# A change to a kernel

A Trainium2 kernel in raw Bass. Each change is traced through the code before it is run; then its result is given, and at the end why.

## The inputs

From the reference program:

~~~python
kernel_name = 'mk_xattn_ffn_d2_seqx_r4_24dd04'
~~~

The reference program's inputs, by name, type and shape:

~~~text
x: float32 [16, 256, 256]
ctx_1024: float32 [16, 120, 256]
fside_BxSxS2_0: float32 [16, 256, 120]
mask_BxS2_bf1: bool [16, 120]
L0_xattn_Wq: float32 [1024, 256]
L0_xattn_Wkv: float32 [2048, 256]
L0_xattn_Wout: float32 [256, 1024]
L0_xattn_b_out: float32 [256]
L0_ffn_Wg: float32 [8, 256]
L0_ffn_W1: float32 [8, 512, 256]
L0_ffn_W2: float32 [8, 256, 512]
L0_ffn_W3: float32 [8, 512, 256]
L1_xattn_Wq: float32 [256, 256]
L1_xattn_bq: float32 [256]
L1_xattn_Wk: float32 [256, 256]
L1_xattn_bk: float32 [256]
L1_xattn_Wv: float32 [256, 256]
L1_xattn_bv: float32 [256]
L1_xattn_beta_risk: float32 []
L1_xattn_beta_prio: float32 []
L1_xattn_beta_impl: float32 []
L1_ffn_weight: float32 [256, 256]
L1_ffn_aux_weight1: float32 [256, 256]
L1_ffn_aux_weight2: float32 [256, 256]
L1_ffn_bias: float32 [256]
~~~

## The kernel

This version passes the check below. Parts that the changes do not touch are left out, as marked.

~~~python
import itertools
from collections import namedtuple
from contextlib import ExitStack
import concourse.bass as bass
from concourse import mybir
ALU = mybir.AluOpType
ACT = mybir.ActivationFunctionType
AX = mybir.AxisListType
F32 = mybir.dt.float32
F32R = mybir.dt.float32r
I32 = mybir.dt.int32
U32 = mybir.dt.uint32
# ... lines 13 to 15 left out
P = 128
B, S, D = 16, 256, 256
J = 120
H, DH = 16, 64
INNER = H * DH
TT = S // P
KD = D // P
MI = INNER // P
GROUPS = 4
HG = H // GROUPS
NT = B * TT
E, CAP, HID = 8, 512, 512
QT = CAP // P
# ... lines 29 to 48 left out
class Batch4:
# ... lines 50 to 55 left out
    def real(self):
        return not isinstance(self.n, int) or 0 <= self.n < B
    def at_least(self, n):
        return not isinstance(self.n, int) or self.n >= n
def pipeline(eng, body):
    for n in range(-1, 4):
        body(Batch(0, n))
    with eng.Fori(2, (B - 2) // 2) as i:
        for c in range(2):
# ... lines 65 to 71 stand in the diff
        def ps(name):
            return ctx.enter_context(nc.psum_tensor("ap_" + name, [P, 512], F32))
        def sem(name):
            return ctx.enter_context(nc.semaphore("a_" + name))
# ... lines 76 to 86 left out
        xres = [sb(f"xres{n}", [P, TT, D]) for n in range(2)]
# ... lines 88 to 90 left out
        mask8 = sb("mask8", [P, B * J], U8)
        bias = sb("bias", [P, B, J], BF16)
        xt = [sb(f"xt{n}", [P, KD, S]) for n in range(2)]
        xth = [sb(f"xth{n}", [P, KD, S], F32R) for n in range(2)]
        xtl = [sb(f"xtl{n}", [P, KD, S], F32R) for n in range(2)]
        qt = [sb(f"qt{n}", [P, MI, S]) for n in range(2)]
# ... lines 97 to 99 left out
        negmax = [sb(f"negmax{n}", [P, 2, TT * 2]) for n in range(2)]
        den = [sb(f"den{n}", [P, 2, TT * 2]) for n in range(2)]
        rden = [sb(f"rden{n}", [P, 2, TT * 2]) for n in range(2)]
        pt = [sb(f"pt{n}", [J, 2, 2, S]) for n in range(2)]
# ... lines 104 to 110 stand in the diff
        var = [sb(f"var{n}", [P, TT]) for n in range(2)]
        rstd_x = [sb(f"rstd_b{n}", [P, TT]) for n in range(2)]
        rstd_x1 = [sb(f"rstd_second{n}", [P, TT]) for n in range(2)]
        sim_ps = [ps("sim0"), ps("sim1")]
        t_ps = [ps("t0"), ps("t1")]
# ... lines 116 to 134 left out
        x1_done, xn1_done = sem("x1_done"), sem("xn1_done")
        kinds = ("v", "k", "q", "y", "x1t", "gate")
        made = {k: sem("made_" + k) for k in kinds}
        xres_ready = sem("xres_ready")
        out = {k: x1_done if k == "y" else sem("out_" + k) for k in kinds}
        xt_hi, xt_lo = sem("xt_hi"), sem("xt_lo")
        sim_done, biased, maxed, shifted = sem("sim_done"), sem("biased"), sem("maxed"), sem("shifted")
        exped, summed, inverted, normed = sem("exped"), sem("summed"), sem("inverted"), sem("normed")
        pt_made, pt_out = sem("pt_made"), sem("pt_out")
# ... lines 144 to 150 stand in the diff
        xn1_out = xn1_dram.rearrange("(b t p) c -> b p t c", p=P, t=TT)
        JOBS = ([[("k", 0, 2), ("k", 0, 3), ("q", 1, 0)],
                 [("q", 1, 1), ("q", 1, 2), ("x1t", -2, 0)],
                 [("y", -1, 0), ("v", 1, 0)],
                 [("q", 1, 3), ("v", 1, 1), ("gate", -2, 0)]],
                [[("q", 1, 0), ("q", 1, 1)],
                 [("q", 1, 2), ("q", 1, 3), ("x1t", -2, 0)],
                 [("y", -1, 0), ("k", 1, 0)],
                 [("k", 1, 1), ("v", 1, 0), ("v", 1, 1), ("gate", -2, 0)]])
        PARTS = {"v": 2, "k": 2, "q": 4, "y": 1, "x1t": 1, "gate": 1}
        flat = [(par, g, n) for par in range(2) for g in range(GROUPS) for n in range(len(JOBS[par][g]))]
# ... lines 162 to 167 left out
        def before_last(beta, g, n):
            for at in range(flat.index((beta.par, g, n)) - 2, -2 * len(flat), -2):
                par, g0, n0 = flat[at % len(flat)]
                kind, rel, part = JOBS[par][g0][n0]
                b = beta.shift(2 * (at // len(flat)) + par - beta.par + rel)
                if b.real() and not (kind == "y" and final(b)):
                    return kind, b, part
# ... lines 175 to 180 stand in the diff
            return isinstance(b.n, int) and b.n == B - 2
        def output_at(b, bank, t):
            return sim_ps[t][:, 0:D] if final(b) else bank[:, t * D:(t + 1) * D]
        def columns(name):
            n = int(name[1])
            return slice(512 * n, 512 * n + 512) if name[0] == "v" else slice(256 * n, 256 * n + 256)
# ... lines 187 to 198 left out
        def groups(beta, g):
            late = (beta.shift(-1), g + 2) if g < 2 else (beta, g - 2)
# ... lines 201 to 205 left out
        def _(sp):
# ... lines 207 to 216 left out
            def load_context(b):
                if b.at_least(2):
                    sp.wait_ge(ctx_lo, b.turn)
                sp.dma_start(ctxt[:, :, :, :], io["ctxp"][b.turn]).then_inc(ctx_in, 16)
            def load_piece(name):
                src = {"q": io["wqt"], "k": io["wkt"], "v": io["wvt"], "o": io["wot"]}[name[0]]
                src = src[:, 4 * int(name[1]):4 * int(name[1]) + 4, :] if name[0] == "o" else src[:, int(name[1])]
                if name[0] == "o":
                    sp.wait_ge(wv_lo, int(name[1]) + 1)
# ... lines 226 to 232 stand in the diff
                load_piece(name)
            load_context(Batch(0, 0))
            load_piece("k0")
# ... lines 236 to 240 left out
            sp.dma_start(mask8[:, :], io["mask"].rearrange("(a b) j -> a (b j)", a=1).to_broadcast([P, B * J])).then_inc(mask_in, 16)
# ... lines 242 to 244 left out
            sp.dma_start(bout[:, :], io["bout"].rearrange("(a c) -> a c", a=1).to_broadcast([P, D])).then_inc(small_in, 16)
            sp.dma_start(wgt[:, :, :], io["wgt"]).then_inc(small_in, 16)
            load_piece("o0")
            load_piece("o1")
            def block_of(beta):
                c = beta.shift(2)
                if c.real() and c.at_least(2):
                    load_x(c)
                    load_rows(c)
                    if c.par == 0:
# ... lines 255 to 261 stand in the diff
                if beta.shift(1).real():
                    load_residual(beta.shift(1))
# ... lines 264 to 270 stand in the diff
                (lh, ll), (rh, rl) = lhs, rhs
                nc.tensor.matmul(out_ap, lh, rh, start=start, stop=False)
                nc.tensor.matmul(out_ap, lh, rl, start=False, stop=False)
# ... lines 274 to 277 left out
            for n in range(4):
                pe.wait_ge(w_in[PIECES[n]], 16)
                for k in range(KD):
                    last = nc.tensor.matmul((t_ps + pv_ps)[n][:, 0:256], average[:, :],
                                            raw(PIECES[n])[:, k, :], start=k == 0, stop=k == KD - 1)
                last.then_inc(mean_made, 1)
            def output(b, bank, first, last_group, tiles=range(TT)):
                pe.wait_ge(o_hi, nth(b, last_group))
                pe.wait_ge(o_lo, nth(b, last_group))
                for t in tiles:
                    rows = slice(t * P, (t + 1) * P)
                    for m in range(2 * first, 2 * last_group):
                        last = mm3(output_at(b, bank, t), (oth[:, m, rows], otl[:, m, rows]),
                                   (wo[0][:, m, :], wo[1][:, m, :]), m == 0, m == MI - 1)
                return last
            def job(beta, g, n):
                kind, rel, part = JOBS[beta.par][g][n]
                b = beta.shift(rel)
                if not b.real():
# ... lines 297 to 303 stand in the diff
                if not b.at_least(1) and kind == "v":
                    pe.wait_ge(wv_lo, part + 1)
                if kind == "v":
                    if part == 0:
                        pe.wait_ge(ctx_lo, b.turn + 1)
                    for k in range(KD):
                        cols = slice(part * 512, part * 512 + 512)
                        last = mm3(bank[0:J, :], (ctxh[:, k, p, :], ctxl[:, k, p, :]),
                                   (wv[0][:, k, cols], wv[1][:, k, cols]), k == 0, k == KD - 1)
                elif kind == "k":
                    if part == 0:
                        pe.wait_ge(ctx_lo, b.turn + 1)
                    for m in range(2):
                        mi = 2 * part + m
                        cols = slice(mi * P, mi * P + P)
                        for k in range(KD):
                            last = mm3(bank[:, m * 2 * J:(m + 1) * 2 * J], (wk[0][:, k, cols], wk[1][:, k, cols]),
                                       (ctxh[:, k, :, :].rearrange("p a j -> p (a j)"), ctxl[:, k, :, :].rearrange("p a j -> p (a j)")),
                                       k == 0, k == KD - 1)
                elif kind == "q":
                    if part == 0:
                        pe.wait_ge(xt_lo, b.n + 1)
                    for m in range(2):
                        mi = 2 * part + m
                        cols = slice(mi * P, mi * P + P)
                        for k in range(KD):
                            last = mm3(bank[:, m * S:(m + 1) * S], (wq[0][:, k, cols], wq[1][:, k, cols]),
                                       (xth[p][:, k, :], xtl[p][:, k, :]), k == 0, k == KD - 1)
                elif kind == "y":
                    if not b.at_least(1):
# ... lines 334 to 351 stand in the diff
                last.then_inc(made[kind], 1)
            def sim(b, g):
                pe.wait_ge(out["k"], 2 * (b.n - b.par) + g + 1)
# ... lines 355 to 358 left out
                for t in range(TT):
                    for hh in range(2):
                        for odd in range(2):
                            m, rows = 2 * g + hh, slice(DH * odd, DH * odd + DH)
                            at = (t * 2 + hh) * J
                            last = nc.tensor.matmul(sim_ps[odd][:, at:at + J], qt[b.par][rows, m, t * P:(t + 1) * P],
                                                    kt[rows, m, b.par, :], start=True, stop=True)
# ... lines 366 to 380 left out
            def values(b, g):
# ... lines 382 to 389 left out
                for hh in range(2):
                    for odd in range(2):
                        h = HG * g + 2 * hh + odd
                        last = nc.tensor.matmul(pv_ps[g % 2][DH * odd:DH * odd + DH, hh * S:(hh + 1) * S],
                                                v[b.par][:, h * DH:h * DH + DH], pt[g % 2][:, odd, hh, :],
                                                start=True, stop=True)
                last.then_inc(pv_done, 1)
            def last_batch(beta, g):
                bank = job_bank(beta, 2, 0)
# ... lines 399 to 405 stand in the diff
                    values(beta.shift(-1), 3)
                elif g == 2:
                    sim(beta, 2)
                    output(beta.shift(-1), bank, 2, 3, range(1))
                    transposes(beta, 0)
                    output(beta.shift(-1), bank, 3, 4, range(1))
# ... lines 412 to 418 left out
            def block_of(beta):
                for g in range(GROUPS):
# ... lines 421 to 454 left out
        def _(act):
            def lead(name):
# ... lines 457 to 460 left out
                nc.scalar.copy(piece(name, 0), raw(name)).then_inc(w_hi, 1)
            def lead_x(b):
                act.wait_ge(xt_in[b.par], 16 * (b.turn + 1))
                if b.at_least(2):
                    act.wait_ge(made["q"], 4 * (b.n - 1))
                nc.scalar.copy(xth[b.par][:, :, :], xt[b.par][:, :, :]).then_inc(xt_hi, 1)
            def lead_context(b):
                act.wait_ge(ctx_in, 16 * (b.turn + 1))
                if b.at_least(2):
                    act.wait_ge(made["v"], 2 * b.n)
                    act.wait_ge(made["k"], 2 * b.n)
                nc.scalar.copy(ctxh[:, :, :, :], ctxt[:, :, :, :]).then_inc(ctx_hi, 1)
# ... lines 473 to 478 left out
            def job(beta, g, n):
                kind, rel, part = JOBS[beta.par][g][n]
                b = beta.shift(rel)
# ... lines 482 to 488 stand in the diff
                    nc.scalar.copy(v[p][:, part * 512:part * 512 + 512], bank[0:J, :]).then_inc(out["v"], 1)
                elif kind == "k":
                    if b.at_least(2):
                        act.wait_ge(sim_done, 2 * nth(b.shift(-1), part) + 2)
                    nc.scalar.copy(kt[:, 2 * part:2 * part + 2, :, :].rearrange("p a b j -> p (a b j)"),
                                   bank[:, 0:4 * J]).then_inc(out["k"], 1)
                elif kind == "q":
                    if part == 0 and b.at_least(2):
                        act.wait_ge(sim_done, 2 * nth(b.shift(-2), GROUPS))
                    nc.scalar.copy(qt[p][:, 2 * part:2 * part + 2, :].rearrange("p a b -> p (a b)"),
                                   bank[:, :]).then_inc(out["q"], 1)
# ... lines 500 to 506 stand in the diff
                    act.wait_ge(pt_made, 2 * n + odd + 1)
                    if odd == 0 and (b.at_least(1) or g >= 2):
                        act.wait_ge(pv_done, n - 1)
                    nc.scalar.copy(pt[g % 2][:, odd, :, :].rearrange("p a b -> p (a b)"),
                                   t_ps[odd][0:J, :]).then_inc(pt_out, 1)
# ... lines 512 to 518 stand in the diff
                n = nth(b, g)
                if g == 0 and odd == 0:
                    act.wait_ge(rstd_done[0], b.n + 1)
                act.wait_ge(shifted, 2 * n + odd + 1)
# ... lines 523 to 526 left out
            def block_of(beta):
                for g in range(GROUPS):
# ... lines 529 to 560 left out
        def _(pool):
            pool.memset(average[:, :], 1.0 / D).then_inc(consts_set, 1)
            pool.memset(neghalf[:, :], -0.5).then_inc(consts_set, 1)
            pool.memset(ident[:, :], 0.0).then_inc(consts_set, 1)
# ... lines 565 to 578 left out
            def shift(b, g):
                n = nth(b, g)
                for odd in range(2):
                    pool.wait_ge(maxed, 2 * n + odd + 1)
                    ap = prob[g % 4][:, odd, :, :]
                    nc.gpsimd.tensor_tensor(ap, ap, negmax[g % 2][:, odd, :].unsqueeze(2).to_broadcast([P, TT * 2, J]),
                                            ALU.add).then_inc(shifted, 1)
# ... lines 586 to 592 left out
            def add_output_bias(b):
# ... lines 594 to 596 left out
                nc.gpsimd.tensor_tensor(xres[b.par][:, :, :], xres[b.par][:, :, :],
                                        bout[:, :].unsqueeze(1).to_broadcast([P, TT, D]), ALU.add).then_inc(xres_ready, 1)
# ... lines 599 to 624 left out
        def _(dve):
            def lower(out_ap, whole, hi, signal):
                return nc.vector.tensor_tensor(out_ap, whole, hi.bitcast(F32), ALU.subtract).then_inc(signal, 1)
            def statistics(which, b, src):
# ... lines 629 to 637 left out
                if which == 0:
                    if b.at_least(1):
                        dve.wait_ge(rstd_done[0], b.n)
                    nc.vector.tensor_scalar(var[0][:, :], mv[0][:, :, 1], float(DH), DH * EPS, ALU.mult, ALU.add).then_inc(var_done[0], 1)
                else:
                    nc.vector.tensor_scalar(var[1][:, :], mv[1][:, :, 1], EPS, None, ALU.add).then_inc(var_done[1], 1)
# ... lines 644 to 664 left out
            for j in range(3):
                nc.vector.memset(steps[:, 15, j:j + 1], 2 * j + 2).then_inc(steps_set, 1)
            nc.vector.memset(steps[:, 16, :], 1).then_inc(steps_set, 1)
            nc.vector.memset(steps[:, 17, :], 0).then_inc(steps_set, 1)
            dve.wait_ge(steps_set, 5)
            nc.vector.tensor_scalar(steps[:, 14, :], steps[:, 15, :], 2, None, ALU.logical_shift_left).then_inc(steps_set, 1)
            dve.wait_ge(steps_set, 6)
            nc.vector.tensor_scalar(steps[:, 12:14, :], steps[:, 14:16, :], 4, None, ALU.logical_shift_left).then_inc(steps_set, 1)
            dve.wait_ge(steps_set, 7)
            nc.vector.tensor_scalar(steps[:, 8:12, :], steps[:, 12:16, :], 8, None, ALU.logical_shift_left).then_inc(steps_set, 1)
            dve.wait_ge(steps_set, 8)
            nc.vector.tensor_scalar(steps[:, 1:8, :], steps[:, 9:16, :], 16, None, ALU.logical_shift_left).then_inc(steps_set, 1)
# ... lines 677 to 693 left out
            nc.vector.tensor_scalar(bias[:, :, :].rearrange("p b j -> p (b j)"), mask8[:, :], -NEG, NEG,
                                    ALU.mult, ALU.add).then_inc(bias_set, 1)
# ... lines 696 to 698 left out
            def job(beta, g, n):
                kind, rel, part = JOBS[beta.par][g][n]
                b = beta.shift(rel)
                if not b.real() or kind not in ("y", "gate"):
# ... lines 703 to 721 stand in the diff
                    dve.wait_ge(rstd_done[1], b.n + 1)
                    for t in range(TT):
                        last = nc.vector.tensor_scalar(scores[:, :, bass.ds(TT * b.n + t, 1)].rearrange("p e t -> p (e t)"),
                                                       bank[:, t * E:(t + 1) * E], rstd_x1[p][:, t:t + 1], None, ALU.mult)
                    last.then_inc(out["gate"], 1)
            def add_bias(b, g):
# ... lines 728 to 730 left out
                for odd in range(2):
# ... lines 732 to 734 left out
                    nc.vector.tensor_tensor(prob[g % 4][:, odd, :, :], sim_ps[odd][:, 0:4 * J].rearrange("p (a j) -> p a j", j=J),
                                            bias[:, bass.ds(b.n, 1), :].to_broadcast([P, 4, J]), ALU.add).then_inc(biased, 1)
# ... lines 737 to 744 left out
            def sums(b, g):
# ... lines 746 to 749 left out
                nc.vector.tensor_reduce(den[g % 2][:, :, :], prob[g % 4][:, :, :, :], AX.X, ALU.add).then_inc(summed, 1)
# ... lines 751 to 757 left out
            def last_batch(beta, g):
# ... lines 759 to 767 left out
                else:
# ... lines 769 to 776 left out
                    dve.wait_ge(xn1_stored[beta.shift(-1).par], 16 * beta.shift(-1).turn)
            def block_of(beta):
                for g in range(GROUPS):
# ... lines 780 to 786 left out
                    before = (b.shift(-1), GROUPS - 1) if g == 0 else (b, g - 1)
# ... lines 788 to 813 left out
                        rest_x(beta.shift(2))
                    if g == 3 and d.real():
                        if d.at_least(2):
# ... lines 817 to 823 stand in the diff
    RING = 4
    ROUNDS = 17
    FIRST = float(NT * P // 2)
    with ExitStack() as ctx:
        def sb(name, shape, dt=F32):
            return ctx.enter_context(nc.sbuf_tensor("r_" + name, shape, dt))
        def ps(name):
            return ctx.enter_context(nc.psum_tensor("rp_" + name, [P, 512], F32))
        def sem(name):
            return ctx.enter_context(nc.semaphore("r_" + name))
# ... lines 834 to 836 left out
        before = sb("before", [P, P], BF16)
# ... lines 838 to 854 left out
        gsum, count = sb("gsum", [P, E]), sb("count", [P, E])
# ... lines 856 to 898 left out
        ranked, onehot, gathered, found_set, spread, slots_set = late.ranked, late.onehot, late.gathered, late.found_set, late.spread, late.slots_set
        first_gathered = late.first_gathered
        folded, fold_read, bc_set = sem("folded"), sem("fold_read"), sem("bc_set")
# ... lines 902 to 908 stand in the diff
            names += [f"v{2 * i}", f"v{2 * i + 1}", f"k{i}", f"w{i}"]
        shares = [(name, n) for name in names for n in range(SHARES[name[0]])]
        ends = list(itertools.accumulate(THREES))
        FILL = [[(name, None) for name in (EARLY[n] if n < len(EARLY) else ())] + shares[ends[n] - THREES[n]:ends[n]] for n in range(len(THREES))]
        block = ctx.enter_context(nc.Block())
        @block.sync
        def _(sp):
            def load_context(i):
                if i >= 2:
                    sp.wait_ge(ctx_lo, i - 1)
                sp.dma_start(ctxt[i % 2][:, :, :, :], io["ctxp"][i]).then_inc(ctx_in[i % 2], 16)
            sp.dma_start(wq_n[:, :, :], io["wq1"]).then_inc(fold_in[0], 16)
            sp.dma_start(wk_n[:, :, :], io["wk1"]).then_inc(fold_in[0], 16)
            sp.dma_start(bq[:, :], io["bq"]).then_inc(small_in, 16)
            sp.dma_start(bk[:, :], io["bk"]).then_inc(small_in, 16)
            sp.dma_start(wv_t[:, :, :], io["wv1t"]).then_inc(wv_in, 16)
            load_context(0)
            sp.dma_start(w_t[:, :, :], io["ffwt"]).then_inc(fold_in[1], 16)
            sp.dma_start(a1_n[:, :, :], io["ffa1"]).then_inc(fold_in[1], 16)
            load_context(1)
            sp.dma_start(a2_n[:, :, :], io["ffa2"]).then_inc(a2_in, 16)
            for n in range(2):
                sp.dma_start(wraw[n][:, :, :], io["we"][n]).then_inc(expert_in, 16)
# ... lines 932 to 935 left out
        def _(pool):
            pool.memset(blocks[:, :], 1.0).then_inc(consts, 1)
            pool.wait_ge(consts, 1)
            pool.affine_select(out=blocks[:, :].rearrange("p (e t) -> p e t", e=E), in_=blocks[:, :].rearrange("p (e t) -> p e t", e=E),
                               compare_op=ALU.is_ge, fill=0.0, base=0, pattern=[[-16, E], [0, 16]], channel_multiplier=1).then_inc(consts, 1)
            pool.wait_ge(consts, 2)
            pool.affine_select(out=blocks[:, :].rearrange("p (e t) -> p e t", e=E), in_=blocks[:, :].rearrange("p (e t) -> p e t", e=E),
                               compare_op=ALU.is_ge, fill=0.0, base=15, pattern=[[16, E], [0, 16]], channel_multiplier=-1).then_inc(consts, 1)
# ... lines 944 to 961 left out
            pool.memset(before[:, :], -1.0).then_inc(consts, 1)
# ... lines 963 to 975 left out
            pool.memset(late.A[:, 3, :, :], 0.0).then_inc(consts, 1)
# ... lines 977 to 1012 left out
            beside(16)
            lower_context(6)
            beside(ROUNDS)
# ... lines 1016 to 1021 stand in the diff
                                        in_offset=bass.IndirectOffsetOnAxis(ap=slots[:, 0, q:q + 1], axis=0)).then_inc(first_gathered, 16)
        @block.tensor
        def _(pe):
# ... lines 1025 to 1097 left out
            def spread_peaks():
                pe.wait_ge(max_set, 1)
                nc.tensor.matmul(v_ps[1][:, 0:P], peak[:, 0:1].to_broadcast([P, P]), ident[:, :], start=True, stop=True).then_inc(max_all, 1)
            def fill(n):
                for name, part in FILL[n]:
                    if name == "peak":
                        spread_peaks()
                    elif name == "warm":
                        for _ in range(5):
                            nc.tensor.matmul(m_ps[:, 0:P], ident[:, :], ident[:, :], start=True, stop=True)
                    elif name[:7] == "columns":
                        fold_columns(int(name[7]))
                    elif name[:4] == "fold":
                        fold_squares(int(name[4]), [int(name[5])])
                    else:
                        {"k": second_keys, "w": second_bias, "v": second_values}[name[0]](int(name[1:]), part)
# ... lines 1114 to 1134 left out
            for n in range(ROUNDS):
                tally(n)
                fill(n)
            pe.wait_ge(limits_set, 1)
            nc.tensor.transpose(fold_ps[:, 0:P], limits[:, :].bitcast(F32), ident[:, :]).then_inc(limits_turned, 1)
            fill(ROUNDS)
# ... lines 1141 to 1144 left out
            nc.tensor.matmul(cnt_ps[0][:, :], before[:, :], split[:, :, :, :].rearrange("p e s t -> p (e s t)"),
                             start=True, stop=True).then_inc(counted, 1)
            fill(ROUNDS + 1)
            one_hots(0, fold_ps)
            pe.wait_ge(quarter_set, 5)
            pe.wait_ge(fold_read, 3)
# ... lines 1151 to 1157 stand in the diff
        @block.scalar
        def _(act):
            def lead(out_ap, whole):
                nc.scalar.copy(out_ap, whole).then_inc(weight_hi, 1)
            def lead_context(i):
# ... lines 1163 to 1167 left out
                nc.scalar.copy(ctxh[i % RING][:, :, :, :], ctxt[i % 2][:, :, :, :]).then_inc(ctx_hi, 1)
            def lead_expert(part):
                if part == 0:
                    act.wait_ge(expert_in, 32)
                e, w, cols = part // 4, part // 2 % 2, slice((part % 2) * HID, (part % 2 + 1) * HID)
                nc.scalar.copy(up_h[e][:, w, cols], wraw[e][:, w, cols]).then_inc(expert_hi, 1)
# ... lines 1174 to 1196 left out
            def read_values(b):
                act.wait_ge(v_made, b + 1)
                nc.scalar.copy(values[:, b, :], v_ps[b % 2][0:J, 0:D]).then_inc(v_read, 1)
            def read_ffn():
                act.wait_ge(folded, 4)
                nc.scalar.copy(ffn_w[:, :, :].rearrange("p a b -> p (a b)"), square_ps[2][:, :]).then_inc(fold_read, 1)
            def read(n):
                for name, part in FILL[n]:
                    if name == "fold21":
                        read_ffn()
                    elif part == SHARES.get(name[0], 0) - 1:
                        {"k": read_keys, "w": read_bias, "v": read_values}[name[0]](int(name[1:]))
            act.wait_ge(quarter_set, 1)
            for n in range(4):
                rows = slice(32 * n, 32 * n + 32)
                nc.scalar.copy(quarter[rows, 96:128], ident[rows, rows]).then_inc(quarter_set, 1)
# ... lines 1213 to 1220 left out
            nc.scalar.copy(bqb[:, :, :], bq[:, :].unsqueeze(2).to_broadcast([P, KD, P])).then_inc(bc_set, 1)
# ... lines 1222 to 1229 left out
            nc.scalar.copy(w2b[:, :, :], column_ps[:, 2:4].unsqueeze(2).to_broadcast([P, KD, P])).then_inc(bc_set, 1)
            nc.scalar.copy(u_mean[:, :], column_ps[:, 5:6]).then_inc(u_set, 1)
# ... lines 1232 to 1249 left out
            read(12)
            read(13)
            lead_context(5)
            read(14)
            lead_context(6)
            read(15)
            lead_context(7)
            read(16)
            lead_expert(4)
            read(17)
            act.wait_ge(grown_set, 1)
            nc.scalar.activation(grown[:, :, :], grown[:, :, :], ACT.Exp).then_inc(grown_set, 1)
            read(18)
            for part in (5, 6, 7):
                lead_expert(part)
            read(19)
        @block.vector
        def _(dve):
            V = nc.vector
            done = [0]
            def then(ins):
                done[0] += 1
# ... lines 1272 to 1288 left out
            V.tensor_tensor(cand[:, :], flipped[:, :].to_broadcast([P, 3]), steps[:, 1, :], ALU.bitwise_xor).then_inc(cand_set, 1)
            def two_bits(n, thresholds):
                t = slice(0, thresholds)
                reach(n, thresholds)
                V.tensor_tensor(pre[:, t], cand[:, t], flips[:, n, t], ALU.bitwise_xor).then_inc(pre_set, 1)
                if n == 2:
                    V.tensor_reduce(peak[:, :], turned[:, :], AX.X, ALU.max).then_inc(max_set, 1)
                if n == 6:
                    dve.wait_ge(max_all, 1)
                    V.tensor_reduce(expert_max[:, :], v_ps[1][:, 0:P].rearrange("p (e r) -> p e r", e=E), AX.X, ALU.max).then_inc(max_set, 1)
# ... lines 1299 to 1308 left out
            dve.wait_ge(cand_set, ROUNDS + 1)
# ... lines 1310 to 1315 left out
            V.tensor_tensor(split[:, :, 0, :], scores[:, :, :], least, ALU.is_gt).then_inc(split_set, 1)
            V.tensor_tensor(split[:, :, 1, :], scores[:, :, :], least, ALU.is_equal).then_inc(split_set, 1)
            flat = "p e s t -> p (e s t)"
            dve.wait_ge(consts, VALUES)
            dve.wait_ge(counted, ROUNDS + 1)
            then(V.tensor_tensor_scan(running[:, :, :, :].rearrange(flat), keep[:, :, :, :].rearrange(flat), cnt_ps[1][:, :],
                                      0.0, ALU.mult, ALU.add))
            dve.wait_ge(counted, ROUNDS + 2)
# ... lines 1324 to 1346 left out
            def read_slots(n, bank):
                lo, hi = OF[n]
                dve.wait_ge(spread, n + 1)
                V.tensor_scalar(slots[:, lo:hi, :], bank[:, 0:QT * (hi - lo)].rearrange("p (e q) -> p e q", q=QT), FIRST, None,
                                ALU.add).then_inc(slots_set, 1)
# ... lines 1352 to 1367 left out
            V.tensor_reduce(gsum[:, :], grown[:, :, :], AX.X, ALU.add).then_inc(grown_sum, 1)
# ... lines 1369 to 1383 left out
def second_layer(nc, io, ctx, x2_dram, out_dram, ident, second, small, sems, homes, banks, ended):
    _, keys_m, keys_bias, values, ffn_w, _ = second
    SC = D ** -0.5
    def sb(name, shape, dt=F32):
        return ctx.enter_context(nc.sbuf_tensor("l_" + name, shape, dt))
# ... lines 1389 to 1392 left out
    def sem(name):
        return sems[SECOND_SEMAPHORES.index(name)]
# ... lines 1395 to 1438 left out
    def second_sync(sp):
# ... lines 1440 to 1467 left out
        for n in range(2):
            sp.wait_ge(stored[n], 16 * (B // 2))
    def second_tensor(pe):
        def transposes(which, b):
# ... lines 1472 to 1477 left out
            rows = (x2, x3)[which][b.c % 4]
# ... lines 1479 to 1483 left out
        def scores(b):
# ... lines 1485 to 1530 left out
    def second_scalar(act):
# ... lines 1532 to 1538 left out
        def xt_copy(which, b):
# ... lines 1540 to 1542 left out
            nc.scalar.copy(xt[which][:, :, :].rearrange(flat), xt_ps[which][:, :]).then_inc(xt_out[which], 1)
# ... lines 1544 to 1551 left out
        def pt_copy(b):
# ... lines 1553 to 1555 left out
            nc.scalar.copy(pt[:, :], pt_ps[0:J, 0:S]).then_inc(pt_out, 1)
# ... lines 1557 to 1573 left out
    def second_gpsimd(pool):
# ... lines 1575 to 1577 left out
        def rsqrt(n):
            rows = slice(int(not n.real()), 1 + int(n.shift(-3).real()))
            pool.wait_ge(mv_done, n.n + 1)
            nc.gpsimd.tensor_tensor(var[:, rows, :], mv[n.c % 2][:, rows, :, 1], eps[:, rows, :], ALU.add).then_inc(var_done, 1)
            pool.wait_ge(var_done, n.n + 1)
            nc.gpsimd.tensor_tensor(rstd[n.c % 4][:, rows, :], var[:, rows, :], neghalf[:, rows, :], ALU.pow).then_inc(rstd_done, 1)
        def add_keys(b):
            pool.wait_ge(sided_a, b.n + 1)
            nc.gpsimd.tensor_tensor(sided[b.c % 2][:, :, :], sided[b.c % 2][:, :, :],
                                    keys_bias[:, bass.ds(b.n, 1), :].to_broadcast([P, TT, J]), ALU.add).then_inc(sided_b, 1)
# ... lines 1588 to 1682 left out
def experts_and_second_layer(nc, io, x1_dram, xn1_dram, out_dram, ident, expert_max, expert_inv, weights, slots, xg, second, small, late):
# ... lines 1684 to 1687 left out
    with ExitStack() as ctx:
        def sb(name, shape, dt=F32):
            return ctx.enter_context(nc.sbuf_tensor("e_" + name, shape, dt))
        def ps(name):
            return ctx.enter_context(nc.psum_tensor("ep_" + name, [P, 512], F32))
        def sem(name):
            return ctx.enter_context(nc.semaphore("e_" + name))
# ... lines 1695 to 1706 left out
        t_ps = [ps("t0"), ps("t1")]
# ... lines 1708 to 1732 left out
        def _(sp):
            sp.dma_start(wg[:, :, :].rearrange("p e c -> p (e c)"), io["wg"].rearrange("(a e) c -> a (e c)", a=1).to_broadcast([P, E * D])).then_inc(small_in, 16)
            sp.dma_start(betas[:, :], io["betas"].unsqueeze(0).to_broadcast([P, 3])).then_inc(second_small_in, 16)
            sp.dma_start(bias_w[:, :], io["ffb"].unsqueeze(0).to_broadcast([P, D])).then_inc(second_small_in, 16)
            sp.dma_start(value_bias[:, :], io["bv"].rearrange("(a c) -> a c", a=1).to_broadcast([J, D])).then_inc(second_small_in, 16)
            def load(i, c):
                sp.dma_start(wraw[c][:, :, :], io["we"][2 * i + c]).then_inc(w_in[c], 16)
# ... lines 1740 to 1745 left out
        def _(pool):
            def gather(i, c):
                e = 2 * i + c
                if e == 5:
                    pool.wait_ge(late.slots_set, 3)
                for q in range(QT):
                    pool.indirect_dma_start(out=xg[c][:, q, :], out_offset=None, in_=xn1_dram,
                                            in_offset=bass.IndirectOffsetOnAxis(ap=slots[:, e, q:q + 1], axis=0)).then_inc(x_in[c], 16)
            def scatter(e):
# ... lines 1755 to 1758 left out
                for q in range(QT):
# ... lines 1760 to 1763 left out
                    pool.indirect_dma_start(out=x1_dram, out_offset=bass.IndirectOffsetOnAxis(ap=slots[:, e, q:q + 1], axis=0),
                                            in_=y[c][:, q, :], in_offset=None, compute_op=ALU.add).then_inc(added[c], 16)
# ... lines 1766 to 1790 left out
        def _(pe):
# ... lines 1792 to 1796 left out
            def turn(i, c):
                e = 2 * i + c
                if isinstance(e, int) and e == 0:
                    pe.wait_ge(late.first_gathered, 16 * QT)
# ... lines 1801 to 1827 left out
            def down(e, c):
# ... lines 1829 to 1832 left out
                if isinstance(e, int) and e == 0:
                    pe.wait_ge(late.slots_set, 3)
                for q in range(QT):
                    if not (isinstance(e, int) and e == 0) and q % 2 == 0:
                        pe.wait_ge(y_done, 2 * e - 1 + q // 2)
                    for m in range(HT):
                        rows, cols = slice(q * P, (q + 1) * P), slice(m * D, (m + 1) * D)
# ... lines 1840 to 1844 left out
            def late_one_hots():
                pe.wait_ge(late.onehot, 3)
# ... lines 1847 to 1849 left out
                last.then_inc(late.gathered, 1)
            def late_spread():
                pe.wait_ge(late.found_set, 3)
# ... lines 1853 to 1855 left out
                last.then_inc(late.spread, 1)
# ... lines 1857 to 1890 left out
        def _(act):
            def leading(i, c):
                e = 2 * i + c
                for k in range(KD):
# ... lines 1895 to 1897 left out
                    nc.scalar.copy(xgh[:, k, :], t_ps[k][:, :]).then_inc(t_hi, 1)
# ... lines 1899 to 1913 left out
            def body(i, c):
                e = 2 * i + c
                there = not (isinstance(i, int) and i == E // 2 - 1 and c == 1)
                for m in range(HT):
# ... lines 1918 to 1923 left out
                    if m == 0:
                        nc.scalar.copy(down_h[c][:, :], wraw[c][:, 2, :]).then_inc(down_hi, 1)
                    if m in (1, 2) and there and not (isinstance(e, int) and e == 0):
                        if m == 1:
                            act.wait_ge(w_in[1 - c], 16 * (i + c))
                        nc.scalar.copy(up_h[1 - c][:, m - 1, :], wraw[1 - c][:, m - 1, :]).then_inc(up_hi, 1)
# ... lines 1930 to 1932 left out
                    nc.scalar.copy(hh[c][:, m, :], hid[m % 2][:, :]).then_inc(h_hi, 1)
# ... lines 1934 to 1948 left out
        def _(dve):
            V = nc.vector
            V.tensor_scalar(negmax[:, :], expert_max[:, :], -1.0, None, ALU.mult).then_inc(signs, 1)
            V.tensor_scalar(halfinv[:, :], expert_inv[:, :], 0.5, None, ALU.mult).then_inc(signs, 1)
            def score(i, c):
                e = 2 * i + c
                if isinstance(e, int) and e == 0:
                    dve.wait_ge(late.first_gathered, 16 * QT)
# ... lines 1957 to 1966 left out
            def rest(i, c):
                e = 2 * i + c
                for k in range(KD):
                    dve.wait_ge(t_hi, 2 * e + (k + 1))
                    V.tensor_tensor(xgl[:, k, :], t_ps[k][:, :], xgh[:, k, :].bitcast(F32), ALU.subtract).then_inc(t_lo, 1)
# ... lines 1972 to 1974 left out
            def late_own_blocks():
                dve.wait_ge(late.gathered, 3)
                V.tensor_tensor(late.found[:, :, :], y_ps[0][:, 0:48].rearrange("p (e b) -> p e b", e=3), late.own[:, 0:3, :],
                                ALU.mult).then_inc(late.found_set, 1)
            def late_slots():
                dve.wait_ge(late.spread, 3)
                V.tensor_scalar(slots[:, 5:, :], y_ps[1][:, 0:3 * QT].rearrange("p (e q) -> p e q", q=QT), float(NT * P // 2), None,
                                ALU.add).then_inc(late.slots_set, 1)
            rest(0, 0)
            def body(i, c):
# ... lines 1985 to 1991 left out
                for m in range(HT):
                    dve.wait_ge(tanh_done, HT * e + (m + 1))
                    V.scalar_tensor_tensor(out=hid[m % 2][:, :], in0=hid[m % 2][:, :], scalar=1.0, in1=u_ps[m % 2][:, :],
                                           op0=ALU.add, op1=ALU.mult).then_inc(gated_done, 1)
# ... lines 1996 to 2021 left out
            V.tensor_tensor(coef[:, :], betas[:, 0:1], betas[:, 1:2], ALU.add).then_inc(betas_added, 1)
# ... lines 2023 to 2032 left out
def layout(inputs):
# ... lines 2034 to 2036 left out
    ctx = a["ctx_1024"].transpose(0, 2, 1).reshape(B, KD, P, J).transpose(0, 2, 1, 3)
# ... lines 2038 to 2049 left out
def program(nc, io, out_dram):
    x1_dram = nc.dram_tensor("x1", [B * S, D], F32, kind="Internal").ap()
    xn1_dram = nc.dram_tensor("xn1", [B * S, D], F32, kind="Internal").ap()
    with ExitStack() as ctx:
        def sb(name, shape, dt=F32):
            return ctx.enter_context(nc.sbuf_tensor(name, shape, dt))
# ... lines 2056 to 2062 stand in the diff
                  sb("second_values", [J, B, D]), sb("second_ffn", [P, KD, D]), sb("second_value_bias", [J, D]))
        with ExitStack() as of_experts:
            def ring(name, shape, dt):
                return [of_experts.enter_context(nc.sbuf_tensor(f"{name}{n}", shape, dt)) for n in range(2)]
            weights = (ring("expert_raw", [P, 3, KD * HID], F32), ring("expert_up_hi", [P, 2, KD * HID], F32R),
                       ring("expert_up_lo", [P, 2, KD * HID], F32R), ring("expert_down_hi", [P, KD * HID], F32R),
                       ring("expert_down_lo", [P, KD * HID], F32R))
            slots = of_experts.enter_context(nc.sbuf_tensor("slots", [P, E, QT], U32))
            xg = ring("tokens", [P, QT, D], F32)
            def kept(name, shape, dt):
                return of_experts.enter_context(nc.sbuf_tensor("late_" + name, shape, dt))
            late = Late(kept("low", [P, E, NT], F16), kept("high", [P, E, NT], F16), kept("values_of", [P, 32, NT], F16),
# ... lines 2075 to 2081 stand in the diff
    import concourse.bacc as bacc
    from concourse.bass_utils import run_bass_kernel_spmd
    nc = bacc.Bacc("TRN2", target_bir_lowering=False, num_devices=1)
    arrays, io = {}, {}
    for name, a in layout(inputs).items():
        a = np.ascontiguousarray(a)
        arrays[f"in_{name}"] = a
        io[name] = nc.dram_tensor(f"in_{name}", a.shape, mybir.dt.from_np(a.dtype), kind="ExternalInput").ap()
    out_dram = nc.dram_tensor("out", [B, S, D], F32, kind="ExternalOutput").ap()
    program(nc, io, out_dram)
    result = run_bass_kernel_spmd(nc, [arrays], core_ids=[0])
    return result.results[0]["out"]
~~~

## The check

Each version is built for the chip and then run in the instruction-level simulator with its race detector on. The run must end, and the outputs must be finite and agree with the reference within bounds. A version can fail by a data race, a semaphore race, a deadlock, NaN or inf, wrong values, a read of memory that it has not written, or a refusal by the build. The simulator fills memory that was never written with NaN and refuses most reads of bytes that still belong to an earlier tile.

## Change 1, to the kernel above

~~~diff
--- before.py
+++ after.py
@@ -65,7 +65,7 @@
             body(Batch(i, c))
     for n in range(B - 2, B + 2):
         body(Batch(0, n))
-def first_attention(nc, io, x1_dram, xn1_dram, ident, scores, steps, flips):
+def first_attention(nc, io, x1_dram, xn1_dram, ident, scores, steps, flips, last_rows, last_rows_stored):
     with ExitStack() as ctx:
         def sb(name, shape, dt=F32):
             return ctx.enter_context(nc.sbuf_tensor("a_" + name, shape, dt))
@@ -104,7 +104,7 @@
         oth = sb("oth", [P, MI, S], F32R)
         otl = sb("otl", [P, MI, S], F32R)
         x1 = [sb(f"x1{n}", [P, TT, D]) for n in range(2)]
-        xn1 = [sb(f"xn1{n}", [P, TT, D]) for n in range(2)]
+        xn1 = [sb("xn1", [P, TT, D]), last_rows]
         x1t = sb("x1t", [P, KD, S])
         bn = [sb(f"bn{n}", [P, TT, 6]) for n in range(2)]
         mv = [sb(f"mv{n}", [P, TT, 2]) for n in range(2)]
@@ -144,7 +144,7 @@
         pv_done, o_hi, o_lo = sem("pv_done"), sem("o_hi"), sem("o_lo")
         x1_stored = [sem(f"x1_stored{n}") for n in range(2)]
         steps_set = sem("steps_set")
-        xn1_stored = [sem(f"xn1_stored{n}") for n in range(2)]
+        xn1_stored = [sem("xn1_stored"), last_rows_stored]
         x_dram = io["x"].rearrange("b (t p) c -> b p t c", p=P)
         xt_dram = io["xt"]
         x1_out = x1_dram.rearrange("(b t p) c -> b p t c", p=P, t=TT)
@@ -175,6 +175,8 @@
             return None
         def count(kind, b, part):
             return PARTS[kind] * b.n + part + 1
+        def released(kind, b, part):
+            return TT * (b.n + 1) if kind in ("y", "x1t") else count(kind, b, part)
         def final(b):
             return isinstance(b.n, int) and b.n == B - 1
         def next_to_last(b):
@@ -226,7 +228,7 @@
                 sp.dma_start(raw(name), src).then_inc(w_in[name], 16)
             def load_residual(b):
                 if b.at_least(2):
-                    sp.wait_ge(x1_done, b.n - 1)
+                    sp.wait_ge(x1_done, TT * (b.n - 1))
                 sp.dma_start(xres[b.par][:, :, :], x_dram[b.n]).then_inc(xres_in[b.par], 16)
             load_x(Batch(0, 0))
             for name in ("q0", "q1", "q2", "q3"):
@@ -255,7 +257,7 @@
                         load_context(c)
                 b = beta.shift(-2)
                 if b.real():
-                    sp.wait_ge(x1_done, b.n + 1)
+                    sp.wait_ge(x1_done, TT * (b.n + 1))
                     sp.dma_start(x1_out[b.n], x1[b.par][:, :, :]).then_inc(x1_stored[b.par], 16)
                     sp.wait_ge(xn1_done, b.n + 1)
                     sp.dma_start(xn1_out[b.n], xn1[b.par][:, :, :]).then_inc(xn1_stored[b.par], 16)
@@ -264,7 +266,7 @@
             pipeline(sp, block_of)
             for n in range(2):
                 sp.wait_ge(x1_stored[n], 16 * (B // 2))
-                sp.wait_ge(xn1_stored[n], 16 * (B // 2))
+            sp.wait_ge(xn1_stored[0], 16 * (B // 2))
         @block.tensor
         def _(pe):
             def mm3(out_ap, lhs, rhs, start, stop):
@@ -297,7 +299,7 @@
                     return
                 before = before_last(beta, g, n)
                 if before:
-                    pe.wait_ge(out[before[0]], count(*before))
+                    pe.wait_ge(out[before[0]], released(*before))
                 bank, p = job_bank(beta, g, n), b.par
                 if not b.at_least(1) and kind in "qk":
                     pe.wait_ge(w_lo, PIECES.index(f"{kind}{part}") + 1)
@@ -334,18 +336,25 @@
                         pe.wait_ge(w_lo, len(PIECES) - 2)
                     if final(b):
                         output(b, bank, 2, 3)
-                    last = output(b, bank, 3 if final(b) else 0, GROUPS, range(1, TT) if next_to_last(b) else range(TT))
+                    if final(b):
+                        for t in range(TT):
+                            output(b, bank, 3, GROUPS, range(t, t + 1)).then_inc(made["y"], 1)
+                        return
+                    output(b, bank, 0, GROUPS, range(1, TT) if next_to_last(b) else range(TT)).then_inc(made["y"], TT)
+                    return
                 elif kind == "x1t":
-                    pe.wait_ge(x1_done, b.n + 1)
                     for t in range(TT):
+                        pe.wait_ge(x1_done, TT * b.n + t + 1 if final(b) else TT * (b.n + 1))
                         for k in range(KD):
-                            last = nc.tensor.transpose(bank[:, k * S + t * P:k * S + (t + 1) * P],
+                            last = nc.tensor.transpose((t_ps[t] if final(b) else bank)[:, k * S + t * P:k * S + (t + 1) * P],
                                                        x1[p][:, t, k * P:(k + 1) * P], ident[:, :])
+                        last.then_inc(made["x1t"], 1)
+                    return
                 else:
-                    pe.wait_ge(out["x1t"], b.n + 1)
                     if not b.at_least(1):
                         pe.wait_ge(centred, 5)
                     for t in range(TT):
+                        pe.wait_ge(out["x1t"], TT * b.n + t + 1 if final(b) else TT * (b.n + 1))
                         for k in range(KD):
                             last = nc.tensor.matmul(bank[:, t * E:(t + 1) * E], x1t[:, k, t * P:(t + 1) * P],
                                                     wgt[:, k, :], start=k == 0, stop=k == KD - 1)
@@ -399,7 +408,7 @@
                 if g == 1:
                     sim(beta, 1)
                     before = before_last(beta, 2, 0)
-                    pe.wait_ge(out[before[0]], count(*before))
+                    pe.wait_ge(out[before[0]], released(*before))
                     output(beta.shift(-1), bank, 0, 2, range(1))
                     transposes(beta.shift(-1), 3)
                     job(beta, 1, 2)
@@ -482,7 +491,8 @@
                 if not b.real() or kind in ("y", "gate"):
                     return
                 bank, p = job_bank(beta, g, n), b.par
-                act.wait_ge(made[kind], count(kind, b, part))
+                if kind != "x1t":
+                    act.wait_ge(made[kind], count(kind, b, part))
                 if kind == "v":
                     if part == 0 and b.at_least(2):
                         act.wait_ge(pv_done, nth(b.shift(-2), GROUPS))
@@ -500,7 +510,14 @@
                 elif kind == "x1t":
                     if b.at_least(1):
                         act.wait_ge(made["gate"], b.n)
-                    nc.scalar.copy(x1t[:, :, :].rearrange("p a b -> p (a b)"), bank[:, :]).then_inc(out["x1t"], 1)
+                    if final(b):
+                        for t in range(TT):
+                            rows = slice(t * P, (t + 1) * P)
+                            act.wait_ge(made["x1t"], TT * b.n + t + 1)
+                            nc.scalar.copy(x1t[:, :, rows], t_ps[t][:, :].rearrange("p (a b) -> p a b", a=KD)[:, :, rows]).then_inc(out["x1t"], 1)
+                        return
+                    act.wait_ge(made["x1t"], TT * (b.n + 1))
+                    nc.scalar.copy(x1t[:, :, :].rearrange("p a b -> p (a b)"), bank[:, :]).then_inc(out["x1t"], TT)
             def pt_copy(b, g):
                 n = nth(b, g)
                 for odd in range(2):
@@ -512,7 +529,7 @@
             def out_leading(b, g):
                 n = nth(b, g)
                 if g == 0 and b.at_least(1):
-                    act.wait_ge(made["y"], b.n)
+                    act.wait_ge(made["y"], TT * b.n)
                 act.wait_ge(pv_done, n + 1)
                 nc.scalar.copy(oth[:, 2 * g:2 * g + 2, :].rearrange("p a b -> p (a b)"), pv_ps[g % 2][:, :]).then_inc(o_hi, 1)
             def exps(b, g, odd):
@@ -703,19 +720,20 @@
                     return
                 bank, p = job_bank(beta, g, n), b.par
                 if kind == "y":
-                    dve.wait_ge(made["y"], b.n + 1)
+                    if not final(b):
+                        dve.wait_ge(made["y"], TT * (b.n + 1))
                     dve.wait_ge(xres_ready, b.n + 1)
                     if b.at_least(2):
                         dve.wait_ge(x1_stored[p], 16 * b.turn)
-                        dve.wait_ge(made["x1t"], b.n - 1)
+                        dve.wait_ge(made["x1t"], TT * (b.n - 1))
                     if final(b):
                         for t in range(TT):
-                            last = nc.vector.tensor_tensor(x1[p][:, t, :], output_at(b, bank, t), xres[p][:, t, :], ALU.add)
-                        last.then_inc(x1_done, 1)
+                            dve.wait_ge(made["y"], TT * b.n + t + 1)
+                            nc.vector.tensor_tensor(x1[p][:, t, :], output_at(b, bank, t), xres[p][:, t, :], ALU.add).then_inc(x1_done, 1)
                     else:
                         nc.vector.tensor_tensor(x1[p][:, :, :], bank[:, :].rearrange("p (t c) -> p t c", t=TT),
-                                                xres[p][:, :, :], ALU.add).then_inc(x1_done, 1)
-                    dve.wait_ge(x1_done, b.n + 1)
+                                                xres[p][:, :, :], ALU.add).then_inc(x1_done, TT)
+                    dve.wait_ge(x1_done, TT * (b.n + 1))
                     statistics(1, b, x1[p])
                 else:
                     dve.wait_ge(made["gate"], b.n + 1)
@@ -817,7 +835,7 @@
                             dve.wait_ge(xn1_stored[d.par], 16 * d.turn)
                         normal_x1(d)
             pipeline(dve, block_of)
-def route(nc, io, ident, scores, expert_max, expert_inv, second, weights, xn1_dram, slots, xg, steps, flips, late):
+def route(nc, io, ident, scores, expert_max, expert_inv, second, weights, xn1_dram, slots, xg, steps, flips, late, last_rows_stored):
     gt, keys_m, keys_bias, values, ffn_w, _ = second
     wraw, up_h, up_l, down_h, down_l = weights
     PAIRS = B // 2
@@ -902,7 +920,7 @@
         summed, meaned, parts_set, u_set = sem("summed"), sem("meaned"), sem("parts_set"), sem("u_set")
         k_made, k_read, w_made, w_read, v_made, v_read = (sem(n) for n in ("k_made", "k_read", "w_made", "w_read", "v_made", "v_read"))
         EARLY = (("warm",), ("fold00",), ("fold01",), ("columns0",), ("columns1", "peak"), ("fold10",), ("fold11",), (), (), ("fold20",), ("fold21",))
-        THREES = (0, 0, 0, 0, 0, 0, 0, 3, 3, 2, 2, 6, 6, 6, 6, 6, 4, 3, 16, 17)
+        THREES = (0, 0, 0, 0, 0, 0, 0, 5, 5, 2, 2, 6, 6, 6, 6, 6, 4, 3, 16, 10, 2, 1)
         SHARES = {"v": 2, "k": 4, "w": 2}
         names = ["v0", "v1", "v2", "v3", "k0", "w0", "k1", "w1"]
         for i in range(2, PAIRS):
@@ -1016,6 +1034,7 @@
             lower_context(7)
             pool.wait_ge(counted, ROUNDS + 1)
             lower_expert(4)
+            pool.wait_ge(last_rows_stored, 16 * (B // 2))
             pool.wait_ge(slots_set, 1)
             for q in range(QT):
                 pool.indirect_dma_start(out=xg[0][:, q, :], out_offset=None, in_=xn1_dram,
@@ -1151,7 +1170,9 @@
             spread_out(0, sum_ps)
             fill(ROUNDS + 2)
             one_hots(1, cnt_ps[0])
+            fill(ROUNDS + 3)
             spread_out(1, cnt_ps[1])
+            fill(ROUNDS + 4)
             pe.wait_ge(slots_set, 1)
             pe.wait_ge(grown_sum, 1)
             nc.tensor.matmul(sum_ps[:, 0:E], onesf[:, :], gsum[:, :], start=True, stop=True).then_inc(grown_sum, 1)
@@ -2056,7 +2077,9 @@
         ident = sb("ident", [P, P])
         scores = sb("scores", [P, E, NT])
         steps, flips = sb("search_steps", [P, 18, 3], U32), sb("search_flips", [P, 17, 3], U32)
-        first_attention(nc, io, x1_dram, xn1_dram, ident, scores, steps, flips)
+        last_rows = sb("last_rows", [P, TT, D])
+        last_rows_stored = ctx.enter_context(nc.semaphore("last_rows_stored"))
+        first_attention(nc, io, x1_dram, xn1_dram, ident, scores, steps, flips, last_rows, last_rows_stored)
         expert_max, expert_inv = sb("expert_max", [P, E]), sb("expert_inv", [P, E])
         small = (sb("second_betas", [P, 3]), sb("second_coef", [P, 1]), sb("second_bias_w", [P, D]))
         second = (sb("second_fold", [P, KD, D]), sb("second_keys", [P, B * KD, J]), sb("second_bias", [P, B, J]),
@@ -2075,7 +2098,7 @@
                         kept("token_of", [P, NT], F16), kept("own", [P, 4, 16], F32), kept("quarter", [P, P + 96], F16),
                         kept("A", [P, 4, 32, NT], F16), kept("C", [P, 3, 16, NT], F16), kept("found", [P, 3, 16], F16),
                         *(of_experts.enter_context(nc.semaphore("late_" + name)) for name in Late._fields[9:]))
-            route(nc, io, ident, scores, expert_max, expert_inv, second, weights, xn1_dram, slots, xg, steps, flips, late)
+            route(nc, io, ident, scores, expert_max, expert_inv, second, weights, xn1_dram, slots, xg, steps, flips, late, last_rows_stored)
             experts_and_second_layer(nc, io, x1_dram, xn1_dram, out_dram, ident, expert_max, expert_inv, weights, slots, xg, second, small, late)
 def kernel(**inputs):
     import numpy as np
~~~

### Trace

**Step 1. Hunks in order.**
1. `first_attention` gains `last_rows, last_rows_stored`.
2. `xn1[1]` becomes the outer buffer `last_rows`.
3. `xn1_stored[1]` becomes the outer semaphore.
4. New `released`: TT per batch for `y` and `x1t`.
5. `load_residual` waits `TT * (b.n - 1)` on `x1_done`.
6. SP's store of x1 waits `TT * (b.n + 1)`.
7. Of `xn1_stored`, SP's tail waits only on `xn1_stored[0]`.
8. PE `job` waits `released(*before)`.
9. PE `y`, `x1t` and gate are split per tile for the final batch; its transposes go to `t_ps[t]`.
10. PE `last_batch` uses `released`.
11. ACT `job` skips the general wait for `x1t`.
12. ACT `x1t` copies per tile for the final batch.
13. `out_leading` waits `TT * b.n` on `made["y"]`.
14. DVE `y` waits and increments per tile for the final batch.
15. `route` signature.
16. `THREES` grows from 20 to 22 entries.
17. Pool waits on `last_rows_stored` before the first gather.
18. PE calls `fill(ROUNDS + 3)` and `fill(ROUNDS + 4)`.
19. `program` allocates the buffer and semaphore and passes them on.

**Step 2. `last_rows` and the moved wait (hunks 1-3, 7, 17, 19).** Odd batches 1, 3, ..., 15 store from `xn1[1]`: eight DMAs of 16, so `last_rows_stored` ends at 128. Pool waits `16 * (B // 2)` = 128 before the `indirect_dma_start` that reads `xn1_dram`. Can the bytes be reused while the last store runs? `last_rows` comes from the outer `ctx`, which outlives `route`, so they cannot. Even batches are still awaited by SP through `xn1_stored[0]`. Later gathers follow on Pool, after the same wait. The in-loop reuse wait `xn1_stored[d.par], 16 * d.turn` reads the same list. This place closes on the Pool wait.

**Step 3. Counts of `x1_done` and `made["y"]` (hunks 4-6, 8-10, 13, 14).** Non-final batches add TT = 2. Batch 0 gives 2, batch 7 gives 16, batch 14 gives 30; batch 15 adds 1 and 1, giving 31 and 32. SP for batch 0 waits 2, for batch 15 waits 32. `load_residual` for batch 2 waits 2, which is batch 0's add. DVE for batch 15 waits 31 and 32 on `made["y"]`, matching the two single increments. `out_leading` for batch 15 waits 30, batch 14's total. `released("y", 14, 0)` is 30. The printed counts agree.

Is an increment of 2 by an engine instruction legal? The Trainium skill's overview states that compute semaphores go by 1, while nothing printed shows a refusal for 2. A residual doubt stays for the build.

**Step 4. Final `y` banks.** `output_at(b, bank, t)` gives `sim_ps[t]`. PE finishes tile 0 and increments to 31; DVE then reads `sim_ps[0]` while PE writes `sim_ps[1]`. These are different banks, so the PSUM page's collision rule is respected.

**Step 5. Final `x1t` banks.** At n = 17, `("x1t", -2, 0)` is batch 15. Tile t transposes into `t_ps[t]`, in columns `k*256 + t*128`, and ACT copies `[:, :, rows]` of the same bank, so columns agree. Do earlier ACT reads of `t_ps` end first? `pt_copy` for batch 15 group 3 feeds `values(15, 3)`, then `oth`, then the final `y`, then `x1_done` 31, on which PE waits. The chain passes through completions, though the wait inside `values` is left out. `made["x1t"]` reaches 31 and 32; ACT waits for each. `out["x1t"]` then reaches 31 and 32, which the gate matmuls await for each tile. No fault shows. `gate` still increments once for each batch, so `made["gate"], b.n` stands.

**Step 6. `THREES` sum.** Shares: v0-v15 two each = 32, k0-k7 four each = 32, w0-w7 two each = 16; total 80. Old: 3+3+2+2+30+4+3+16+17 = 80. New: 5+5+2+2+30+4+3+16+10+2+1 = 80. Every share is still issued. The first counts of 5 shift earlier shares forward; PE and ACT build from the same `FILL`, but the context waits inside the helpers are left out.

**Step 7. Who runs entries 20 and 21?** `FILL` now has indices 0 to 21. PE calls 0-16 in the loop, then `fill(ROUNDS)`, `fill(ROUNDS + 1)`, `fill(ROUNDS + 2)` = 19, and the new 20 and 21. ACT evacuates by `read(n)`, which walks the same `FILL[n]` and calls a reader when `part == SHARES.get(name[0], 0) - 1`. Does ACT call `read(20)` and `read(21)`? The printed tail is `read(18)`, the expert parts 5, 6, 7, `read(19)`, and directly `@block.vector`. The diff has no hunk there.

**Step 8. Which shares are lost?** The last ten shares, indices 70-79, are v14 (70, 71), v15 (72, 73), k7 (74-77), w7 (78, 79). `FILL[18]` ends at 66. `FILL[19]` takes 67-76, `FILL[20]` takes 77 and 78, that is `(k7, 3)` and `(w7, 0)`, and `FILL[21]` takes `(w7, 1)`. The readers trigger on `(k7, 3)` and `(w7, 1)`, both outside `read(19)`. So `read_keys(7)` and `read_bias(7)` never run. Before the change `FILL[19]` took 63-79 and both ran.

**Step 9. Consequence.** The reader bodies are left out, but the names bind them to ACT, and `second` holds `second_keys` [P, B*KD, J] and `second_bias` [P, B, J]. Pair 7 is batches 14 and 15. Their keys and bias stay in PSUM. `second_gpsimd` adds `keys_bias[:, bass.ds(b.n, 1), :]` for every batch, and the scores use `keys_m`. For b = 14 the read meets bytes nobody wrote under these names; these tensors are allocated after `first_attention` released its own.

Could it hang first? PE's k7 and w7 would need earlier banks free: k6 ends at index 67 and w6 at 69, both in `read(19)`. A hang needs a wait on k7's own read, such as a bank shared by keys and bias; those lines are left out. Nothing printed waits on the missing `k_read` or `w_read` total.

**Step 10. Weighing.** The certain fault is the missing evacuation of pair 7. Its first visible effect should be the second layer's read of unwritten `second_keys` or `second_bias`, which the simulator fills with NaN or refuses. NaN in the output is the nearest alternative, then a deadlock through an unseen wait. The increment of 2 is a small build doubt. The forecast is a read of memory never written.

Verdict before the run: it reads memory that it has not written, or goes out of bounds (chance of passing: 5 in 100).

### Result

The version read memory that it had not written, or went out of bounds.

~~~text
RuntimeError: Attempt to read data for sbuf tensor second_bias (id: 81) accessed memory that's potentially conflicting with
  - a_wvlo (line 71, 
~~~

## Trying a fix

Steps 7 to 9 found this fault: `second_bias` (id 81) lacks pair 7 because nothing calls `read(20)` and `read(21)`, so the read meets bytes of `a_wvlo`. The message is cut after "line 71, ". Both calls must follow `read(19)`; the first also restores `read_keys(7)`.

~~~diff
--- before.py
+++ after.py
@@ -1285,4 +1285,6 @@
                 lead_expert(part)
             read(19)
+            read(20)
+            read(21)
         @block.vector
         def _(dve):
~~~

The Scalar queue now walks `FILL` up to its last entry, 21: `read(20)` meets `(k7, 3)` and `read(21)` meets `(w7, 1)`, in the order in which PE issues them. Nothing printed makes PE's last fills wait on a later Scalar instruction, so a deadlock is unlikely. The remaining risk is a bank shared in left-out lines, or a race that the first failure hid. A pass is likely. Chance of passing: 87 in 100.

The patched version passed the check.

The pass confirms that the two calls were what the change lacked; the patched version was not run on a chip. The patch cures the fault, adds no ordering beyond the missing copies, and gives up no part of the change. That `read_bias` fills `second_bias`, and that the earlier entries of `FILL` all have their reads, rests on left-out lines. No other edit was needed for the pass, and neither call was tested alone.

## Why change 1 failed

The deciding rule comes from the code: every `FILL` entry that holds the last share of a key, bias or value needs its `read` on ACT. In the kernel before the change, `FILL[19]` took shares 63 to 79, so `read(19)` covered pair 7.

A chip would be harmed: stale bytes would likely enter the second layer's scores as a bias (not run).

The trace in hindsight. The forecast of the trace was right, and for the right cause. Step 7 decided it by setting PE's calls up to entry 21 against ACT's last call; step 8 named the lost shares, and its arithmetic holds on a recount.

Steps 5, 6 and 9 rested partly on left-out lines: the wait in `values`, the context waits and the reader bodies. Step 9 left open whether the keys or the bias would be reported, and the message settles it for the bias. The result also settles that no hang came first. The doubt in step 3 about an increment of TT is closed for the build and the simulator, since the patched version keeps it and passes; for a chip it is not run.

To carry over. When a shared schedule table such as `THREES` gains entries, check that every engine that walks it, the one that fills PSUM and the one that reads it out, has a call for each new index that holds work for it; on ACT that is an entry with a last share. A correct total of shares does not show this.
